# A change to a kernel

A Trainium2 kernel in Tile. Each change is traced through the code before it is run; then its result is given, and at the end why.

## The inputs

From the reference program:

~~~python
kernel_name = 'mk_prb_d1_jaxref_r4_ea2a1b'
~~~

The reference program's inputs, by name, type and shape:

~~~text
L0_attn_u: float32 [1, 2048, 1024]
L0_attn_Lambda_ri: float32 [64, 2]
L0_attn_p_ri: float32 [64, 2]
L0_attn_q_ri: float32 [64, 2]
L0_attn_Vc_ri: float32 [64, 64, 2]
L0_attn_Ct_ri: float32 [1, 64, 2]
L0_attn_Bp: float32 [64, 1]
L0_attn_D: float32 [1]
L0_attn_log_step: float32 [1]
L0_ffn_gate_Wq: int32 [2752, 512]
L0_ffn_up_Wq: int32 [2752, 512]
L0_ffn_down_Wq: int32 [1024, 1376]
L0_ffn_gate_scale: float32 [2752, 16]
L0_ffn_gate_zero: float32 [2752, 16]
L0_ffn_up_scale: float32 [2752, 16]
L0_ffn_up_zero: float32 [2752, 16]
L0_ffn_down_scale: float32 [1024, 43]
L0_ffn_down_zero: float32 [1024, 43]
~~~

## The kernel

This version passes the check below.

~~~python
import numpy as np
import concourse.bass as bass
from concourse import mybir
F16 = mybir.dt.float16
F32 = mybir.dt.float32
I32 = mybir.dt.int32
AF = mybir.ActivationFunctionType
ALU = mybir.AluOpType
PSUM = bass.MemoryType.PSUM
DRAM = bass.MemoryType.DRAM
P = 128
T = 2048
H = 1024
INTER = 2752
NPAIR = 10
NJ = 21
N_GRAN = 2 * NJ + 1 + 2 * NPAIR + 2
G_MIX = 2 * NJ
G_WD = G_MIX + 1
S4_AT = 8
BEHIND = {4: 12, 5: 15}
WD_AT = (4, 5, 6, 7, 12, 13, 14, 15, 16, 17)
XS_AT = range(10, 16)
XS_ORDER = (0, 1, 3, 4, 5, 7)
G_WP = G_WD + 2 * NPAIR
XS = 64.0
WS = 1024.0
HS = 4.0
KS = 64.0
EPS = 1e-5
OFF = np.array([64 * b + 2 * (31 - r) + n for b in range(2) for n in range(2) for r in range(32)])
PROD = {1: (0, 3), 2: (1, 1), 3: (6, 0), 4: (3, 6), 5: (2, 2), 6: (5, 5), 7: (4, 4)}
GROUPS = [(0, 4), (4, 7), (7, 10)]
class Engine:
    def __init__(self, tc, engine):
        self.tc, self.engine, self.pin = tc, engine, False
    def __getattr__(self, name):
        method = getattr(self.engine, name)
        def issue(*args, **kw):
            ins = method(*args, **kw)
            return self.tc.keep_in_program_order(ins) if self.pin else ins
        return issue
def build(nc, tc, x, xp, raw_d, sz_d, par_d, vct_d, tab_d, csrow_d, out):
    from contextlib import ExitStack
    es = ExitStack()
    with es:
        pool = lambda name, **k: es.enter_context(tc.tile_pool(name=name, **k))
        dr = pool("dr", bufs=1, space=DRAM)
        cst = pool("cst", bufs=1)
        u8 = pool("u8", bufs=14)
        hp_ = pool("h", bufs=10)
        hfp = pool("hf", bufs=3)
        psp = pool("ps", bufs=8, space=PSUM)
        XSP = [[dr.tile([P, 2, 4, 512], F16, name=f"XSP{c}{f}") for f in range(4)] for c in range(2)]
        HSP = [dr.tile([7, P, NPAIR, 1024], F16, name=f"HSP{c}") for c in range(2)]
        HPL = [dr.tile([P, 2, 3, 512], F16, name=f"HPL{c}") for c in range(2)]
        WDN = dr.tile([7, P, NPAIR, 1024], F16, name="WDN")
        WPN = dr.tile([P, 2, 2048], F16, name="WPN")
        KP = dr.tile([2, 1280], F16, name="KP")
        def htile(name):
            return hp_.tile([P, 512], F32, tag="h", name=name)
        def bank(name):
            return psp.tile([P, 512], F32, tag="ps", name=name)
        V, A = Engine(tc, nc.vector), Engine(tc, nc.scalar)
        SP, G, PE = Engine(tc, nc.sync), nc.gpsimd, nc.tensor
        warm = cst.tile([P, 1], F32, name="warm")
        G.memset(warm, 0.0)
        A.activation(warm, warm, AF.Silu)
        mhalf = cst.tile([P, 1], F32, name="mhalf")
        G.memset(mhalf, -0.5)
        xf = {}
        def xtile(cp, f):
            if (cp, f) not in xf:
                xf[cp, f] = u8.tile([P, 2, 4, 512], F16, tag="u8", name=f"x{cp}_{f}")
            return xf[cp, f]
        def split(dst, src):
            A.copy(dst[:, 0], src)
            V.tensor_tensor(dst[:, 1], src, dst[:, 0], ALU.subtract)
        def to_xt(cp, f, s, src):
            SP.dma_start_transpose(
                xtile(cp, f).rearrange("p a b c -> p (a b) c")[:, :, s * P : (s + 1) * P],
                src.rearrange("p a b -> p (a b)"),
            )
        def piece(name):
            return hfp.tile([P, 2, 2, 512], F16, tag="hf", name=name)
        xin = {}
        def fetch(*ts):
            for t in ts:
                xin[t] = u8.tile([P, 2048], F32, tag="u8", name=f"n{t}")
                SP.dma_start(xin[t][:, 0:1024], xp[t * P : (t + 1) * P, :])
        rs, los = {}, {}
        def norm_stat(t):
            st = cst.tile([P, 2, 6], F32, tag="st", bufs=3, name=f"st{t}")
            for i in range(2):
                V.bn_stats(st[:, i, :], xin[t][:, 512 * i : 512 * i + 512])
            mv = cst.tile([P, 2], F32, tag="mv", bufs=3, name=f"mv{t}")
            V.bn_aggr(mv, st)
            r = rs[t] = cst.tile([P, 2], F32, tag="rs", bufs=3, name=f"rs{t}")
            G.tensor_scalar(r[:, 0:1], mv[:, 1:2], EPS, XS**-2, ALU.add, ALU.mult)
            G.tensor_tensor(r[:, 0:1], r[:, 0:1], mhalf, ALU.pow)
            G.tensor_scalar(r[:, 1:2], mv[:, 0:1], r[:, 0:1], -1.0, ALU.mult, ALU.mult)
        def halves(t):
            pc = xin[t][:, 1024:2048].bitcast(F16).rearrange("p (a b c) -> p a b c", a=2, b=2)
            return xin[t][:, 0:1024].rearrange("p (a b) -> p a b", a=2), pc
        def norm_hi(t):
            xv, pc = halves(t)
            A.activation(xv, xv, AF.Identity, bias=rs[t][:, 1:2], scale=rs[t][:, 0:1])
            A.copy(pc[:, :, 0], xv)
        def norm_lo(t):
            xv, pc = halves(t)
            los[t] = V.tensor_tensor(pc[:, :, 1], xv, pc[:, :, 0], ALU.subtract)
            cp, c, s = t // 8, t // 4 % 2, t % 4
            for i in range(2):
                to_xt(cp, (3, 1, 7, 0)[2 * c + i], s, pc[:, i])
        def norm(t):
            norm_stat(t)
            norm_hi(t)
            norm_lo(t)
        def combine(cp, half):
            ks = slice(2 * half, 2 * half + 2)
            hl = lambda f: [xtile(cp, f)[:, i, ks, :] for i in range(2)]
            a, c = (piece(f"{n}{cp}{half}").rearrange("p a b c -> p (a b c)").bitcast(F32)
                    .rearrange("p (a b) -> p a b", a=2) for n in ("ta", "tc"))
            def put(f, src):
                d = hl(f)
                A.copy(d[0], src)
                V.tensor_tensor(d[1], src, d[0], ALU.subtract)
            (h11, l11), (h12, l12), (h21, l21), (h22, l22) = (hl(f) for f in (3, 7, 1, 0))
            V.tensor_tensor(a, h12, h11, ALU.subtract)
            V.tensor_tensor(a, a, l12, ALU.add)
            V.tensor_tensor(a, a, l11, ALU.subtract)
            put(2, a)
            V.tensor_tensor(a, h22, a, ALU.subtract)
            V.tensor_tensor(a, a, l22, ALU.add)
            put(5, a)
            V.tensor_tensor(c, h21, a, ALU.subtract)
            V.tensor_tensor(c, c, l21, ALU.add)
            put(6, c)
            V.tensor_tensor(a, a, h11, ALU.subtract)
            V.tensor_tensor(a, a, l11, ALU.subtract)
            put(4, a)
        ea = ExitStack()
        with ea:
            poola = lambda name, **k: ea.enter_context(tc.tile_pool(name=name, **k))
            wfp = poola("wf", bufs=4)
            natp = poola("nat", bufs=2)
            dqp = poola("dq", bufs=2)
            rawt = {}
            def load_raw(gi):
                raw = dqp.tile([P, 16, 32], I32, tag="raw", name=f"raw{gi}")
                ld = SP if gi < 4 or gi == G_MIX else G
                ld.dma_start(raw, raw_d[gi].rearrange("p (a b) -> p a b", a=16))
                sz = dqp.tile([P, 2, 16], F32, tag="sz", bufs=4, name=f"sz{gi}")
                ld.dma_start(sz, sz_d[gi])
                return raw, sz
            def unpack(gi):
                raw, sz = load_raw(gi) if gi not in rawt else rawt.pop(gi)
                w = dqp.tile([P, 7, 256], F32, tag="w", bufs=2, name=f"w{gi}")
                wv = w.rearrange("p a b -> p (a b)")[:, 0:1024]
                q = wv.bitcast(I32).rearrange("p (a b c) -> p a b c", a=16, b=2)
                V.tensor_scalar(q[:, :, 0, :], raw, 4, 15, ALU.logical_shift_right, ALU.bitwise_and)
                V.tensor_scalar(q[:, :, 1, :], raw, 15, None, ALU.bitwise_and)
                return w, sz
            def scale_v(w, sz):
                w3 = w.rearrange("p a b -> p (a b)")[:, 0:1024].rearrange("p (a b) -> p a b", a=16)
                bc = lambda k: sz[:, k].unsqueeze(2).to_broadcast([P, 16, 64])
                V.tensor_tensor(w3, w3.bitcast(I32), bc(1), ALU.subtract)
                V.scalar_tensor_tensor(w3, w3, WS, bc(0), ALU.mult, ALU.mult)
            def scale_a(gi, w, sz):
                wv = w.rearrange("p a b -> p (a b)")
                sc = dqp.tile([P, 2, 16], F32, tag="sc", name=f"sc{gi}")
                G.tensor_scalar(sc[:, 0], sz[:, 0], WS, None, ALU.mult)
                G.tensor_tensor(sz[:, 1], sz[:, 1], sc[:, 0], ALU.mult)
                G.tensor_scalar(sc[:, 1], sz[:, 1], -1.0, None, ALU.mult)
                for g in range(16):
                    A.activation(
                        wv[:, 64 * g : 64 * g + 64], wv[:, 64 * g : 64 * g + 64].bitcast(I32), AF.Identity,
                        bias=sc[:, 1, g : g + 1], scale=sc[:, 0, g : g + 1],
                    )
            def dequant(gi, on_act=True):
                w, sz = unpack(gi)
                if on_act:
                    scale_a(gi, w, sz)
                else:
                    scale_v(w, sz)
                return w
            def factors(gi, w, b_side):
                op = ALU.subtract if b_side else ALU.add
                V.tensor_tensor(w[:, 4], w[:, 0], w[:, 2], ALU.subtract)
                V.tensor_tensor(w[:, 2], w[:, 2], w[:, 3], op)
                if b_side:
                    V.tensor_tensor(w[:, 5], w[:, 0], w[:, 2], ALU.subtract)
                else:
                    V.tensor_tensor(w[:, 5], w[:, 2], w[:, 0], ALU.subtract)
                V.tensor_tensor(w[:, 6], w[:, 1], w[:, 5], ALU.subtract)
                nat = natp.tile([P, 7, 2, 256], F16, tag="nat", name=f"nat{gi}")
                split(nat.rearrange("p f a b -> p a f b"), w)
                return nat
            def plain_hi(gi, w):
                nat = natp.tile([P, 2, 1024], F16, tag="nat", name=f"natp{gi}")
                A.copy(nat[:, 0], w.rearrange("p a b -> p (a b)")[:, :1024])
                return nat
            def plain_lo(nat, w):
                V.tensor_tensor(nat[:, 1], w.rearrange("p a b -> p (a b)")[:, :1024], nat[:, 0], ALU.subtract)
            def plain_t(gi, nat):
                pl, tag = (hfp, "hf") if gi == G_MIX else (wfp, "wf")
                wf = pl.tile([P, 16, P], F16, tag=tag, name=f"wf{gi}")
                last[0] = SP.dma_start_transpose(wf, nat.rearrange("p a b -> p (a b)"))
                return wf
            last = [None]
            def keep_x(cp, f):
                with tc.issue_after(last[0].ins):
                    SP.dma_start(XSP[cp][f], xf[cp, (3, 1, 7, 0)[f]])
            def load_w(j):
                r = []
                for gi in (2 * j, 2 * j + 1):
                    if gi in BEHIND:
                        with tc.issue_after(los[BEHIND[gi]].ins):
                            w, sz = unpack(gi)
                        scale_a(gi, w, sz)
                    else:
                        w = dequant(gi)
                    nat = factors(gi, w, False)
                    wf = wfp.tile([P, 28, P], F16, tag="wf", name=f"wf{gi}")
                    last[0] = SP.dma_start_transpose(wf, nat.rearrange("p a b c -> p (a b c)"))
                    r.append(wf)
                return r
            def load_wd(p):
                for kq in range(2):
                    gi = G_WD + 2 * p + kq
                    nat = factors(gi, dequant(gi), True)
                    SP.dma_start(
                        WDN[:, :, p, 512 * kq : 512 * kq + 512].rearrange("f p c -> p f c"),
                        nat.rearrange("p f a b -> p f (a b)"),
                    )
            def load_wp(i):
                gi = G_WP + i
                w = dequant(gi)
                nat = plain_hi(gi, w)
                plain_lo(nat, w)
                SP.dma_start(WPN[:, i, :], nat.rearrange("p a b -> p (a b)"))
            PASS = ((0, 0), (0, 1), (1, 0))
            def plain(ps, w, cp, c, by_tile=False):
                xt = [xtile(cp, f) for f in ((3, 1), (7, 0))[c]]
                for ts in [slice(s * P, s * P + P) for s in range(4)] if by_tile else [slice(0, 512)]:
                    for k in range(8):
                        for n, (wi, xi) in enumerate(PASS):
                            PE.matmul(ps[:, ts], w(k, wi), xt[k // 4][:, xi, k % 4, ts],
                                      start=(k == 0 and n == 0), stop=(k == 7 and n == 2))
            def mix(wm, cp, c, by_tile=False):
                ps = bank(f"mix{cp}{c}")
                plain(ps, lambda k, wi: wm[:, 8 * wi + k, :], cp, c, by_tile)
                return ps
            def mix_h(cp, c, ps):
                hi = slice(64, 128)
                sa = htile(f"msa{cp}{c}")
                A.activation(sa[hi], ps[0:64], AF.Silu, scale=1.0 / (XS * WS))
                V.scalar_tensor_tensor(sa[hi], ps[hi], HS / (XS * WS), sa[hi], ALU.mult, ALU.mult)
                pc = piece(f"mpc{cp}{c}")
                A.copy(pc[hi, 0, 0], sa[hi])
                V.tensor_tensor(pc[hi, 0, 1], sa[hi], pc[hi, 0, 0], ALU.subtract)
                SP.dma_start(HPL[cp][0:64, c, 2, :], pc[hi, 0, 0])
                SP.dma_start(HPL[cp][64:128, c, 2, :], pc[hi, 0, 1])
            slots = {}
            def gate_up(j, cp, wf):
                def prod(i, ps, start, stop):
                    fa, fb = PROD[i]
                    xt = xtile(cp, fb)
                    for kt in range(4):
                        for n, (wi, xi) in enumerate(PASS):
                            PE.matmul(
                                ps, wf[kt // 2][:, 4 * fa + 2 * wi + kt % 2, :], xt[:, xi, kt, :],
                                start=(start and kt == 0 and n == 0), stop=(stop and kt == 3 and n == 2),
                                skip_group_check=not start,
                            )
                nm = f"{j}_{cp}"
                isc = 1.0 / (XS * WS)
                bA, bB = bank("A" + nm), bank("B" + nm)
                prod(1, bA, True, True)
                u2 = htile("u2_" + nm)
                A.copy(u2, bA)
                prod(6, bB, True, True)
                V.tensor_tensor(u2, bB, u2, ALU.add)
                prod(2, bA, False, True)
                sa = htile("sa_" + nm)
                A.activation(sa, bA, AF.Silu, scale=isc)
                bC = bank("C" + nm)
                prod(7, bC, True, True)
                u3 = htile("u3_" + nm)
                V.tensor_tensor(u3, bC, u2, ALU.add)
                bD = bank("D" + nm)
                prod(5, bD, True, True)
                hb = htile("hb_" + nm)
                V.tensor_tensor(hb, bD, u3, ALU.add)
                prod(4, bC, False, True)
                ha = htile("ha_" + nm)
                V.tensor_tensor(ha, bC, u2, ALU.add)
                V.scalar_tensor_tensor(ha, ha, HS * isc, sa, ALU.mult, ALU.mult)
                prod(3, bD, False, True)
                V.tensor_tensor(u2, bD, u2, ALU.add)
                A.activation(u2, u2, AF.Silu, scale=isc)
                V.scalar_tensor_tensor(hb, hb, HS * isc, u2, ALU.mult, ALU.mult)
                finish_h(j, cp, ha, hb)
            def gate_up_plain(j, cp, c, wf):
                nm = f"{j}_{cp}{c}"
                isc = 1.0 / (XS * WS)
                bg, bu = bank("g" + nm), bank("u" + nm)
                for m, ps in ((0, bg), (1, bu)):
                    plain(ps, lambda k, wi: wf[k % 4 // 2][:, 8 * wi + 4 * m + k // 4 * 2 + k % 2, :], cp, c)
                h = htile("h_" + nm)
                A.activation(h, bg, AF.Silu, scale=isc)
                V.scalar_tensor_tensor(h, bu, HS * isc, h, ALU.mult, ALU.mult)
                return h
            def finish_h(j, cp, ha, hb):
                nm = f"{j}_{cp}"
                if j == NJ - 1:
                    pc = piece("hpl" + nm)
                    split(pc[:, 0], ha)
                    split(pc[:, 1], hb)
                    SP.dma_start(HPL[cp][:, :, 0:2, :], pc)
                    return
                if j % 2 == 0:
                    slots[cp] = (ha, hb)
                    return
                s0, s2 = slots.pop(cp)
                s1, s3 = ha, hb
                pr = j // 2
                def emit(f0, srcs):
                    pc = piece(f"hf{nm}_{f0}")
                    for i, s in enumerate(srcs):
                        split(pc[:, i], s)
                    n = len(srcs)
                    SP.dma_start(
                        HSP[cp][f0 : f0 + n, :, pr, :].rearrange("f p c -> p f c"),
                        pc[:, :n].rearrange("p f a b -> p f (a b)"),
                    )
                emit(0, (s0, s1))
                s4 = htile("s4_" + nm)
                V.tensor_tensor(s4, s0, s2, ALU.subtract)
                V.tensor_tensor(s2, s2, s3, ALU.add)
                V.tensor_tensor(s0, s2, s0, ALU.subtract)
                V.tensor_tensor(s1, s1, s0, ALU.subtract)
                emit(5, (s0, s1))
                emit(2, (s2, s3))
                emit(4, (s4,))
            s4p = cst.tile([P, 208], F32, name="s4p")
            sm, wx, cf, tmp = s4p[:, 0:32], s4p[:, 32:36], s4p[:, 36:44], s4p[:, 44:46]
            sv = s4p[:, 48:112].rearrange("p (a b) -> p a b", a=8)
            w12 = s4p[:, 112:208].rearrange("p (a b) -> p a b", a=12)
            sgn, ebase = sm[:, 26:27], sm[:, 27:28]
            def s4_coefficients():
                vct = dqp.tile([P, 512], F32, tag="raw", name="s4v")
                SP.dma_start(sm[:, 0:28], par_d)
                SP.dma_start(vct[0:64, 0:257], vct_d)
                G.tensor_scalar(sm[:, 30:31], sm[:, 25:26], -1.0, None, ALU.mult)
                G.tensor_tensor(sm[:, 31:32], ebase, sm[:, 30:31], ALU.pow)
                G.tensor_scalar(sm[:, 28:29], sm[:, 31:32], 2.0, None, ALU.mult)
                G.tensor_scalar(sm[:, 29:31], sm[:, 16:18], -1.0, None, ALU.mult)
                pb = bank("s4b")
                PE.matmul(pb[:, 0:1], vct[0:64, 0:128], vct[0:64, 256:257], start=True, stop=True)
                PE.matmul(pb[:, 1:2], vct[0:64, 128:256], vct[0:64, 256:257], start=True, stop=True)
                V.tensor_tensor(wx[:, 0:1], pb[:, 0:1], sgn, ALU.mult)
                V.tensor_tensor(wx[:, 1:2], sm[:, 22:23], sgn, ALU.mult)
                V.tensor_copy(wx[:, 2:3], pb[:, 1:2])
                V.tensor_copy(wx[:, 3:4], sm[:, 23:24])
                for a in range(2):
                    ur, ui = sm[:, 18 + 2 * a : 19 + 2 * a], sm[:, 19 + 2 * a : 20 + 2 * a]
                    V.tensor_scalar(tmp, wx[:, 2:4], ui, None, ALU.mult)
                    V.scalar_tensor_tensor(cf[:, 2 * a : 2 * a + 2], wx[:, 0:2], ur, tmp, ALU.mult, ALU.add)
                    V.tensor_scalar(tmp, wx[:, 0:2], ui, None, ALU.mult)
                    V.scalar_tensor_tensor(cf[:, 4 + 2 * a : 6 + 2 * a], wx[:, 2:4], ur, tmp, ALU.mult, ALU.subtract)
            def s4_cauchy(qt):
                work = natp.tile([P, 4, 256], F32, tag="nat", name=f"s4n{qt}")
                cs, sn, di, d2 = (work[:, i] for i in range(4))
                SP.dma_start(cs, csrow_d[0, 256 * qt : 256 * qt + 256].partition_broadcast(P))
                SP.dma_start(sn, csrow_d[1, 256 * qt : 256 * qt + 256].partition_broadcast(P))
                V.tensor_scalar(sn, sn, sm[:, 28:29], None, ALU.mult)
                V.scalar_tensor_tensor(di, cs, sm[:, 30:31], sn, ALU.mult, ALU.add)
                V.tensor_scalar(cs, cs, sm[:, 29:30], None, ALU.mult)
                V.tensor_tensor(d2, di, di, ALU.mult)
                V.tensor_tensor(sn, cs, cs, ALU.mult)
                V.tensor_tensor(d2, d2, sn, ALU.add)
                V.reciprocal(d2, d2)
                V.tensor_tensor(sn[0:64], cs[0:64], d2[0:64], ALU.mult)
                V.scalar_tensor_tensor(sn[64:128], di[64:128], -1.0, d2[64:128], ALU.mult, ALU.mult)
                rr = sn.rearrange("p (a b) -> p b a", b=8)
                ps = bank(f"s4s{qt}")
                rows = slice(32 * qt, 32 * qt + 32)
                for l1 in range(8):
                    PE.matmul(ps[rows, 8 * l1 : 8 * l1 + 8], rr[:, l1, :], cf, start=True, stop=True)
                V.tensor_copy(s4p[rows, 48:112], ps[rows, 0:64])
            def s4_kernel():
                big = dqp.tile([P, 1280], F32, tag="w", name="s4a")
                tab, tab2, z = big[:, 0:512], big[:, 512:784], big[:, 784:1168]
                SP.dma_start(tab, tab_d[0])
                SP.dma_start(tab2[0:8], tab_d[1, 0:8, 0:272])
                co, si = sm[:, 0:8], sm[:, 8:16]
                S = lambda i: sv[:, :, i]
                W = lambda i: w12[:, i, :]
                tt = V.tensor_tensor
                M, AD, SB = ALU.mult, ALU.add, ALU.subtract
                tt(W(0), S(1), S(2), M)
                tt(W(2), S(5), S(6), M)
                tt(W(0), W(0), W(2), SB)
                tt(W(1), S(1), S(6), M)
                tt(W(2), S(5), S(2), M)
                tt(W(1), W(1), W(2), AD)
                tt(W(0), W(0), co, M)
                tt(W(1), W(1), co, M)
                tt(W(3), S(3), co, M)
                V.tensor_scalar(W(3), W(3), 1.0, None, AD)
                tt(W(4), S(7), co, M)
                tt(W(5), W(3), W(3), M)
                tt(W(2), W(4), W(4), M)
                tt(W(5), W(5), W(2), AD)
                V.reciprocal(W(5), W(5))
                tt(W(6), W(0), W(3), M)
                tt(W(2), W(1), W(4), M)
                tt(W(6), W(6), W(2), AD)
                tt(W(6), W(6), W(5), M)
                tt(W(6), S(0), W(6), SB)
                tt(W(7), W(1), W(3), M)
                tt(W(2), W(0), W(4), M)
                tt(W(7), W(7), W(2), SB)
                tt(W(7), W(7), W(5), M)
                tt(W(7), S(4), W(7), SB)
                tt(W(8), W(6), co, M)
                tt(W(2), W(7), si, M)
                tt(W(8), W(8), W(2), SB)
                tt(W(9), W(7), co, M)
                tt(W(2), W(6), si, M)
                tt(W(9), W(9), W(2), AD)
                py = bank("s4y")
                pk = py[0:8, 256:384]
                PE.matmul(py[0:8, 0:256], W(8), tab[:, 0:256], start=True, stop=False)
                PE.matmul(py[0:8, 0:256], W(9), tab[:, 256:512], start=False, stop=True)
                tc_, ts_ = tab2[0:8, 0:128], tab2[0:8, 128:256]
                yr, yi = py[0:8, 0:128], py[0:8, 128:256]
                zt = z[0:8, 256:384]
                tt(z[0:8, 0:128], yr, tc_, M)
                tt(zt, yi, ts_, M)
                tt(z[0:8, 0:128], z[0:8, 0:128], zt, SB)
                tt(z[0:8, 128:256], yr, ts_, M)
                tt(zt, yi, tc_, M)
                tt(z[0:8, 128:256], z[0:8, 128:256], zt, AD)
                PE.matmul(pk, tab2[0:8, 256:264], z[0:8, 0:128], start=True, stop=False)
                PE.matmul(pk, tab2[0:8, 264:272], z[0:8, 128:256], start=False, stop=True)
                k = z[:, 256:384]
                V.tensor_copy(k[0:8], pk)
                V.scalar_tensor_tensor(k[0:1, 0:1], sm[0:1, 24:25], KS, k[0:1, 0:1], M, AD)
                kh = cst.tile([8, 2, P], F16, tag="s4kh", name="s4kh")
                split(kh, k[0:8])
                zr = cst.tile([2, P], F16, tag="s4zr", name="s4zr")
                G.memset(zr, 0.0)
                SP.dma_start(KP[:, 0:128], zr)
                SP.dma_start(KP[:, 128:1152].rearrange("a (b c) -> b a c", b=8), kh)
            V.pin = A.pin = SP.pin = True
            fetch(0)
            rawt[G_MIX] = load_raw(G_MIX)
            fetch(1, 2)
            rawt[0] = load_raw(0)
            fetch(3)
            norm_stat(0)
            wq, sq = unpack(G_MIX)
            rawt[1] = load_raw(1)
            fetch(4)
            norm_hi(0)
            scale_v(wq, sq)
            norm_stat(1)
            natm = plain_hi(G_MIX, wq)
            norm_lo(0)
            plain_lo(natm, wq)
            wm = plain_t(G_MIX, natm)
            norm_hi(1)
            w0, s0 = unpack(0)
            norm_stat(2)
            norm_lo(1)
            fetch(5)
            rawt[2] = load_raw(2)
            norm_hi(2)
            w1, s1 = unpack(1)
            norm_stat(3)
            scale_v(w0, s0)
            norm_lo(2)
            rawt[3] = load_raw(3)
            fetch(6)
            norm_hi(3)
            scale_v(w1, s1)
            nat0 = plain_hi(0, w0)
            norm_lo(3)
            plain_lo(nat0, w0)
            wt = {0: [plain_t(0, nat0)]}
            fetch(7)
            nat1 = plain_hi(1, w1)
            norm_stat(4)
            plain_lo(nat1, w1)
            wt[0].append(plain_t(1, nat1))
            fetch(8)
            pm = mix(wm, 0, 0, by_tile=True)
            norm_hi(4)
            norm_stat(5)
            norm_hi(5)
            norm_lo(4)
            norm_stat(6)
            norm_hi(6)
            norm_lo(5)
            fetch(9)
            norm_stat(7)
            norm_hi(7)
            norm_lo(6)
            w2, s2 = unpack(2)
            scale_a(2, w2, s2)
            norm_lo(7)
            fetch(10, 11)
            w3, s3 = unpack(3)
            nat2 = plain_hi(2, w2)
            scale_v(w3, s3)
            plain_lo(nat2, w2)
            wt[1] = [plain_t(2, nat2)]
            nat3 = plain_hi(3, w3)
            plain_lo(nat3, w3)
            wt[1].append(plain_t(3, nat3))
            norm_stat(8)
            V.pin = A.pin = SP.pin = False
            fetch(12)
            mix_h(0, 0, pm)
            def norms(i0, i1):
                for i in range(i0, i1):
                    if i > 8:
                        norm_stat(i)
                    norm_hi(i)
                    norm_lo(i)
                    if i + 5 < 16:
                        fetch(i + 5)
            h0a = gate_up_plain(0, 0, 0, wt[0])
            mix_h(0, 1, mix(wm, 0, 1))
            finish_h(0, 0, h0a, gate_up_plain(0, 0, 1, wt[0]))
            norms(8, 12)
            h1a = gate_up_plain(1, 0, 0, wt[1])
            finish_h(1, 0, h1a, gate_up_plain(1, 0, 1, wt[1]))
            norms(12, 16)
            mix_h(1, 0, mix(wm, 1, 0))
            h0b = gate_up_plain(0, 1, 0, wt[0])
            mix_h(1, 1, mix(wm, 1, 1))
            finish_h(0, 1, h0b, gate_up_plain(0, 1, 1, wt[0]))
            wt[2] = load_w(2)
            keep_x(0, 2)
            combine(0, 0)
            combine(0, 1)
            wt[3] = load_w(3)
            keep_x(1, 2)
            combine(1, 0)
            combine(1, 1)
            h1b = gate_up_plain(1, 1, 0, wt[1])
            finish_h(1, 1, h1b, gate_up_plain(1, 1, 1, wt[1]))
            gate_up(2, 0, wt[2])
            gate_up(3, 0, wt[3])
            for j in range(2, NJ):
                if 3 <= j < NJ - 1:
                    wt[j + 1] = load_w(j + 1)
                if j > 3:
                    gate_up(j, 0, wt[j])
                if j in WD_AT:
                    load_wd(WD_AT.index(j))
                gate_up(j, 1, wt[j])
                if j == NJ - 2:
                    load_wp(0)
                    load_wp(1)
                if j in XS_AT:
                    keep_x(*divmod(XS_ORDER[j - XS_AT[0]], 4))
                if j == S4_AT:
                    s4_coefficients()
                elif S4_AT < j < S4_AT + 5:
                    s4_cauchy(j - S4_AT - 1)
                elif j == S4_AT + 5:
                    s4_kernel()
        bp = pool("b", bufs=1)
        band = bp.tile([P, 2, 1024], F16, name="band")
        for b in range(2):
            for n in range(2):
                p0 = 64 * b + 32 * n
                base = KP[:, 128 - 64 * b - 62 - n :]
                src = bass.AP(base.tensor, base.offset, [[2, 32], [base.ap[0][0], 2], [1, 1024]])
                SP.dma_start(band[p0 : p0 + 32], src)
        wp = bp.tile([P, 2, 2, 1024], F16, name="wp")
        SP.dma_start_transpose(
            wp.rearrange("p a b (c d) -> p (a b c) d", d=P), WPN.rearrange("p a b -> p (a b)")
        )
        osc = 1.0 / (HS * WS)
        def load_conv(cp):
            hpl = bp.tile([P, 2, 3, 512], F16, tag="hpl", bufs=1, name=f"hpl{cp}")
            SP.dma_start(hpl, HPL[cp])
            xc = []
            for c in range(2):
                for kh in range(2):
                    xt = bp.tile([P, 2, 4, 512], F16, tag="xc", bufs=4, name=f"xc{cp}{c}{kh}")
                    SP.dma_start(xt, XSP[cp][2 * c + kh])
                    xc.append(xt)
            return hpl, xc
        def load_factor(cp, i):
            fa, fb = PROD[i]
            wd, hh = [], []
            for g0, g1 in GROUPS:
                n = g1 - g0
                w = u8.tile([P, n, 2, 2, 256], F16, tag="u8", name=f"wd{cp}_{i}_{g0}")
                SP.dma_start_transpose(
                    w.rearrange("p n a b (c d) -> p (n a b c) d", d=P),
                    WDN[fb, :, g0:g1, :].rearrange("p n c -> p (n c)"),
                )
                wd.append(w)
                h = u8.tile([P, n, 2, 512], F16, tag="u8", name=f"hd{cp}_{i}_{g0}")
                SP.dma_start(h.rearrange("p n a b -> p n (a b)"), HSP[cp][fa, :, g0:g1, :])
                hh.append(h)
            return wd, hh
        PASS = ((0, 0), (0, 1), (1, 0))
        SEQ = (1, 2, 6, 7, 4, 5, 3)
        REST = {2: (0, 0), 4: (1, 0), 5: (1, 1), 3: (0, 1)}
        def product(ps, wd, hh, q, stop):
            for gi, (g0, g1) in enumerate(GROUPS):
                for n in range(g1 - g0):
                    for k, (hi, wi) in enumerate(PASS):
                        PE.matmul(
                            ps.rearrange("p (a b) -> p a b", a=2),
                            hh[gi][:, n, hi, q * P : (q + 1) * P], wd[gi][:, n, :, wi, :],
                            start=(g0 + n == 0 and k == 0), stop=(stop and g1 == NPAIR and n == g1 - g0 - 1 and k == 2),
                        )
        def rest(ps, hpl, xc, c, hh, q):
            again = (c, hh) == REST[5]
            ts = slice(q * P, (q + 1) * P)
            cols = slice(512 * hh, 512 * hh + 512)
            for hi, wi in PASS:
                PE.matmul(ps, hpl[:, c, hi, ts], wp[:, 0, wi, cols], start=False, stop=False, skip_group_check=again)
            PE.matmul(ps, hpl[:, c, 2, ts], wp[:, 1, 0, cols], start=False, stop=False, skip_group_check=again)
            PE.matmul(ps, hpl[0:64, c, 2, ts], wp[0:64, 1, 1, cols], start=False, stop=False, skip_group_check=again)
            nk = 8 if hh else 4
            for k in range(nk):
                c0 = max(0, P * k - 512 * hh)
                u0 = 512 * hh + c0 - P * k
                xt = xc[2 * c + k // 4]
                for n, (xi, bi) in enumerate(PASS):
                    PE.matmul(ps[:, c0:512], xt[:, xi, k % 4, ts], band[:, bi, u0 : u0 + 512 - c0],
                              start=False, stop=(k == nk - 1 and n == 2), skip_group_check=again)
        def finish(ps, u, cp, c, hh, q):
            t0 = 1024 * cp + 512 * c + P * q
            cols = slice(512 * hh, 512 * hh + 512)
            o = htile(f"o{cp}{c}{hh}{q}")
            SP.dma_start(o, x[t0 : t0 + P, cols])
            V.scalar_tensor_tensor(o, ps, osc, o, ALU.mult, ALU.add)
            V.scalar_tensor_tensor(o, u, osc, o, ALU.mult, ALU.add)
            SP.dma_start(out[t0 : t0 + P, cols], o)
        for cp in range(2):
            u2, u3 = {}, {}
            hpl = xc = None
            for i in SEQ:
                wd, hh = load_factor(cp, i)
                if i == 1:
                    hpl, xc = load_conv(cp)
                banks = {}
                for q in range(4):
                    ps = banks[q] = bank(f"o{cp}_{i}_{q}")
                    product(ps, wd, hh, q, i not in REST or i == 5)
                    if i in REST and i != 5:
                        rest(ps, hpl, xc, *REST[i], q)
                    if i == 1:
                        u2[q] = htile(f"v2_{cp}{q}")
                        A.copy(u2[q], ps)
                    elif i == 2:
                        finish(ps, u2[q], cp, 0, 0, q)
                    elif i == 6:
                        V.tensor_tensor(u2[q], ps, u2[q], ALU.add)
                    elif i == 7:
                        u3[q] = htile(f"v3_{cp}{q}")
                        V.tensor_tensor(u3[q], ps, u2[q], ALU.add)
                    elif i == 4:
                        finish(ps, u2[q] if False else u3[q], cp, 1, 0, q)
                    elif i == 5:
                        V.tensor_tensor(u2[q], ps, u2[q], ALU.add)
                    else:
                        finish(ps, u2[q], cp, 0, 1, q)
                if i == 5:
                    for q in range(4):
                        rest(banks[q], hpl, xc, *REST[5], q)
                        finish(banks[q], u3[q], cp, 1, 1, q)
def _blocks(a):
    n = a.shape[1] // P
    return a.reshape(a.shape[0], n, P)[:, :, OFF].reshape(a.shape[0], n * P)
def _packed(w):
    return w.reshape(w.shape[0], -1, 32)[:, :, ::-1]
def _granules(i):
    gq, uq, dq = (_packed(i[f"L0_ffn_{n}_Wq"]) for n in ("gate", "up", "down"))
    par = {n: (i[f"L0_ffn_{n}_scale"], i[f"L0_ffn_{n}_zero"]) for n in ("gate", "up", "down")}
    raw = np.empty((N_GRAN, P, 512), np.int32)
    sz = np.empty((N_GRAN, P, 2, 16), np.float32)
    def rows(n, q, r, kh, kq):
        g = slice(8 * kh + 4 * kq, 8 * kh + 4 * kq + 4)
        return q[r][:, g].reshape(P, 128), [a[r][:, g] for a in par[n]]
    for j in range(NJ):
        r = P * j + OFF
        for kq in range(2):
            b = [rows(n, q, r, kh, kq) for n, q in (("gate", gq), ("up", uq)) for kh in range(2)]
            raw[2 * j + kq] = np.concatenate([v[0] for v in b], 1)
            for k in range(2):
                sz[2 * j + kq, :, k] = np.concatenate([v[1][k] for v in b], 1)
    r = P * NJ + OFF[:64]
    raw[G_MIX] = np.concatenate([gq[r], uq[r]]).reshape(P, 512)
    for k in range(2):
        sz[G_MIX, :, k] = np.concatenate([par["gate"][k][r], par["up"][k][r]])
    for p in range(NPAIR):
        for kq in range(2):
            for s, (odd, hh) in enumerate(((1, 1), (1, 0), (0, 1), (0, 0))):
                for m in range(2):
                    r = P * (4 * hh + 2 * kq + m) + np.arange(P)
                    g = slice(4 * p + 2 * odd, 4 * p + 2 * odd + 2)
                    gi, c = G_WD + 2 * p + kq, 2 * s + m
                    raw[gi, :, 64 * c : 64 * c + 64] = dq[r][:, g].reshape(P, 64)
                    for k in range(2):
                        sz[gi, :, k, 2 * c : 2 * c + 2] = par["down"][k][r][:, g]
    for t, g in enumerate(((40, 41), (42, 42))):
        g = list(g)
        for hb in range(8):
            r = P * hb + np.arange(P)
            raw[G_WP + t, :, 64 * hb : 64 * hb + 64] = dq[r][:, g].reshape(P, 64)
            for k in range(2):
                sz[G_WP + t, :, k, 2 * hb : 2 * hb + 2] = par["down"][k][r][:, g]
    return raw, sz
def _tables():
    l = np.arange(H)
    csrow = np.stack([np.cos(np.pi * l / H), np.sin(np.pi * l / H)])
    a = np.arange(P)
    th = 2 * np.pi * np.outer(a, a) / P
    c, s = np.cos(th), np.sin(th)
    tab = np.zeros((2, P, 512))
    tab[0] = np.concatenate([c, s, -s, c], 1)
    tw = 2 * np.pi * np.outer(np.arange(8), a) / H
    d8 = 2 * np.pi * np.outer(np.arange(8), np.arange(8)) / 8
    tab[1, :8, :272] = np.concatenate(
        [np.cos(tw), np.sin(tw), np.cos(d8) * KS / H, -np.sin(d8) * KS / H], 1)
    small = np.zeros((P, 18))
    phi = np.pi * (np.arange(8)[None] + 8 * a[:, None]) / H
    small[:, 0:8], small[:, 8:16] = np.cos(phi), np.sin(phi)
    small[:64, 16], small[64:, 16] = 1, -1
    small[:, 17] = np.e
    return [v.astype(np.float32) for v in (csrow, tab, small)]
def kernel(**inputs):
    import concourse.bacc as _bacc
    import concourse.tile as _tile
    from concourse.bass_utils import run_bass_kernel_spmd as _run
    i = {k: np.asarray(v) for k, v in inputs.items()}
    x = i["L0_attn_u"].reshape(T, H)
    lam, p, q, vc = (i[f"L0_attn_{n}_ri"] for n in ("Lambda", "p", "q", "Vc"))
    ct = i["L0_attn_Ct_ri"].reshape(64, 2)
    both = lambda a: np.concatenate([a, a])
    raw, sz = _granules(i)
    csrow, tab, small = _tables()
    vr, vi = vc[..., 0].T, vc[..., 1].T
    wvec = np.stack([np.concatenate([p[:, 0], p[:, 1]]), np.concatenate([p[:, 1], p[:, 0]])], 1)
    dls = np.broadcast_to(np.concatenate([i["L0_attn_D"], i["L0_attn_log_step"]]), (P, 2))
    arrays = {
        "x": x,
        "xp": _blocks(x),
        "raw": raw,
        "sz": sz,
        "par": np.concatenate([small[:, 0:16], both(lam), both(np.concatenate([ct, q], 1)), wvec, dls, small[:, 16:18]], 1),
        "vct": np.concatenate([vr, vi, vi, vr, i["L0_attn_Bp"]], 1),
        "tab": tab,
        "csrow": csrow,
    }
    arrays = {k: np.ascontiguousarray(v) for k, v in arrays.items()}
    nc = _bacc.Bacc("TRN2", target_bir_lowering=False, num_devices=1)
    args = [
        nc.dram_tensor(f"in_{k}", a.shape, mybir.dt.from_np(a.dtype), kind="ExternalInput").ap()
        for k, a in arrays.items()
    ]
    out = nc.dram_tensor("out", (T, H), F32, kind="ExternalOutput").ap()
    with _tile.TileContext(nc, schedule_with_timeline_sim=True) as tc:
        build(nc, tc, *args, out)
    r = _run(nc, [{f"in_{k}": a for k, a in arrays.items()}], core_ids=[0])
    return r.results[0]["out"].reshape(1, T, H)
~~~

## The check

Each version is built for the chip and then run in the instruction-level simulator with its race detector on. The run must end, and the outputs must be finite and agree with the reference within bounds. A version can fail by a data race, a semaphore race, a deadlock, NaN or inf, wrong values, a read of memory that it has not written, or a refusal by the build. The simulator fills memory that was never written with NaN and refuses most reads of bytes that still belong to an earlier tile. Tile gives a tile its slot at its first write; tiles of one tag take their slots in the order in which the code first writes them, while other ready work may be reordered; a deadlock over slots is found when the kernel is built.

## Change 1, to the kernel above

~~~diff
--- before.py
+++ after.py
@@ -18,7 +18,7 @@
 G_MIX = 2 * NJ
 G_WD = G_MIX + 1
 S4_AT = 8
-BEHIND = {4: 12, 5: 15}
+BEHIND = {}
 WD_AT = (4, 5, 6, 7, 12, 13, 14, 15, 16, 17)
 XS_AT = range(10, 16)
 XS_ORDER = (0, 1, 3, 4, 5, 7)
@@ -203,10 +203,17 @@
             def plain_lo(nat, w):
                 V.tensor_tensor(nat[:, 1], w.rearrange("p a b -> p (a b)")[:, :1024], nat[:, 0], ALU.subtract)
             def plain_t(gi, nat):
-                pl, tag = (hfp, "hf") if gi == G_MIX else (wfp, "wf")
-                wf = pl.tile([P, 16, P], F16, tag=tag, name=f"wf{gi}")
-                last[0] = SP.dma_start_transpose(wf, nat.rearrange("p a b -> p (a b)"))
+                wf = wtile(gi)
+                last[0] = SP.dma_start_transpose(wf[:, 0:16, :], nat.rearrange("p a b -> p (a b)"))
                 return wf
+            def mix_t(nat):
+                for i in range(2):
+                    SP.dma_start_transpose(wtile(i)[:, 16:24, :], nat[:, i])
+            wft = {}
+            def wtile(gi):
+                if gi not in wft:
+                    wft[gi] = wfp.tile([P, 28, P], F16, tag="wf", name=f"wf{gi}")
+                return wft[gi]
             last = [None]
             def keep_x(cp, f):
                 with tc.issue_after(last[0].ins):
@@ -221,7 +228,7 @@
                     else:
                         w = dequant(gi)
                     nat = factors(gi, w, False)
-                    wf = wfp.tile([P, 28, P], F16, tag="wf", name=f"wf{gi}")
+                    wf = wtile(gi)
                     last[0] = SP.dma_start_transpose(wf, nat.rearrange("p a b c -> p (a b c)"))
                     r.append(wf)
                 return r
@@ -247,20 +254,20 @@
                         for n, (wi, xi) in enumerate(PASS):
                             PE.matmul(ps[:, ts], w(k, wi), xt[k // 4][:, xi, k % 4, ts],
                                       start=(k == 0 and n == 0), stop=(k == 7 and n == 2))
-            def mix(wm, cp, c, by_tile=False):
+            def mix(cp, c, by_tile=False):
                 ps = bank(f"mix{cp}{c}")
-                plain(ps, lambda k, wi: wm[:, 8 * wi + k, :], cp, c, by_tile)
+                plain(ps, lambda k, wi: wtile(wi)[:, 16 + k, :], cp, c, by_tile)
                 return ps
             def mix_h(cp, c, ps):
                 hi = slice(64, 128)
                 sa = htile(f"msa{cp}{c}")
                 A.activation(sa[hi], ps[0:64], AF.Silu, scale=1.0 / (XS * WS))
                 V.scalar_tensor_tensor(sa[hi], ps[hi], HS / (XS * WS), sa[hi], ALU.mult, ALU.mult)
-                pc = piece(f"mpc{cp}{c}")
-                A.copy(pc[hi, 0, 0], sa[hi])
-                V.tensor_tensor(pc[hi, 0, 1], sa[hi], pc[hi, 0, 0], ALU.subtract)
-                SP.dma_start(HPL[cp][0:64, c, 2, :], pc[hi, 0, 0])
-                SP.dma_start(HPL[cp][64:128, c, 2, :], pc[hi, 0, 1])
+                pc = htile(f"mpc{cp}{c}").bitcast(F16).rearrange("p (a b) -> p a b", a=2)
+                A.copy(pc[hi, 0], sa[hi])
+                V.tensor_tensor(pc[hi, 1], sa[hi], pc[hi, 0], ALU.subtract)
+                SP.dma_start(HPL[cp][0:64, c, 2, :], pc[hi, 0])
+                SP.dma_start(HPL[cp][64:128, c, 2, :], pc[hi, 1])
             slots = {}
             def gate_up(j, cp, wf):
                 def prod(i, ps, start, stop):
@@ -470,7 +477,7 @@
             natm = plain_hi(G_MIX, wq)
             norm_lo(0)
             plain_lo(natm, wq)
-            wm = plain_t(G_MIX, natm)
+            mix_t(natm)
             norm_hi(1)
             w0, s0 = unpack(0)
             norm_stat(2)
@@ -496,7 +503,7 @@
             plain_lo(nat1, w1)
             wt[0].append(plain_t(1, nat1))
             fetch(8)
-            pm = mix(wm, 0, 0, by_tile=True)
+            pm = mix(0, 0, by_tile=True)
             norm_hi(4)
             norm_stat(5)
             norm_hi(5)
@@ -533,20 +540,20 @@
                     if i + 5 < 16:
                         fetch(i + 5)
             h0a = gate_up_plain(0, 0, 0, wt[0])
-            mix_h(0, 1, mix(wm, 0, 1))
+            mix_h(0, 1, mix(0, 1))
             finish_h(0, 0, h0a, gate_up_plain(0, 0, 1, wt[0]))
             norms(8, 12)
+            combine(0, 0)
             h1a = gate_up_plain(1, 0, 0, wt[1])
+            norms(12, 16)
             finish_h(1, 0, h1a, gate_up_plain(1, 0, 1, wt[1]))
-            norms(12, 16)
-            mix_h(1, 0, mix(wm, 1, 0))
+            keep_x(0, 2)
+            combine(0, 1)
+            mix_h(1, 0, mix(1, 0))
             h0b = gate_up_plain(0, 1, 0, wt[0])
-            mix_h(1, 1, mix(wm, 1, 1))
+            wt[2] = load_w(2)
+            mix_h(1, 1, mix(1, 1))
             finish_h(0, 1, h0b, gate_up_plain(0, 1, 1, wt[0]))
-            wt[2] = load_w(2)
-            keep_x(0, 2)
-            combine(0, 0)
-            combine(0, 1)
             wt[3] = load_w(3)
             keep_x(1, 2)
             combine(1, 0)
~~~

### Trace

1. The hunks in order.
- `BEHIND = {}`: `load_w` always takes the `dequant(gi)` branch.
- `plain_t`, `mix_t`, `wtile`: the mix weights leave tag `hf` for columns 16:24 of `wf0` and `wf1`. All `wf` tiles are `[P, 28, P]` F16.
- `load_w` takes its tile from `wtile(gi)`.
- `mix` reads `wtile(wi)[:, 16 + k, :]`. `mix_h` takes its fp16 piece from tag `h` (10 slots) instead of `hf`.
- `mix_t(natm)` replaces `wm = plain_t(G_MIX, natm)`, and `mix(0, 0, ...)` loses `wm`.
- The unpinned schedule: `combine(0, 0)` moves ahead of `norms(12, 16)`, `combine(0, 1)` and `keep_x(0, 2)` follow `finish_h(1, 0, ...)`, and `load_w(2)` moves ahead of `mix(1, 1)`. Tags `u8`, `hf`, `wf`, `nat`, `h` and `ps` are among those touched.

2. `BEHIND`. `unpack` and `scale_a` run for granules 4 and 5 without the extra edge. Only an ordering hint goes; data dependencies remain. The `los` entries are still made and simply unread. This closes.

3. Mix weights. `natm` is `[P, 2, 1024]`, so `nat[:, i]` is 1024 columns and its transpose is 8 blocks of 128, which fits `[:, 16:24, :]`. Old index `8 * wi + k` was hi or lo by `wi`; the new one is tile `wi`, block `16 + k`, the same data. `plain_t(0, nat0)` and `plain_t(1, nat1)` fill 0:16, and `gate_up_plain` reaches at most 8 + 4 + 2 + 1 = 15. No block is read unwritten. The destination offset is 16·128·2 = 4096 bytes, a multiple of the 32 bytes that the Trainium skill asks of a DMA transpose in SBUF. The dtype is two bytes, and the issuer is SP as before. Slot size was already 28·128·2 = 7168 bytes, the maximum of the tag, so space does not grow. This closes.

4. `mix_h`. `htile` is `[P, 512]` F32, bitcast to 1024 F16, viewed `[P, 2, 512]`. `pc[hi, 0]` and `pc[hi, 1]` are written by `A.copy` and the V subtract before the two stores. Each is `[64, 512]`, the shape of the `HPL` slices. Tag `h` has 10 slots and few are live here (h0a, its partner, two temporaries). Closes.

5. `load_w(2)` ahead of `mix(1, 1)`. `wf` has four slots: wf0, wf1 (at `mix_t`), wf2, wf3. The transpose into `wf4` waits for every reader of `wf0`, including the later-coded `gate_up_plain(0, 1, 1, wt[0])`. Can that reader need `wf4`? It reads `wt[0]`, x1_7 and x1_0, banks and an `h` tile; none comes from `load_w(2)`. The pin is off (`V.pin = A.pin = SP.pin = False`), so other ready work may pass. No cycle from this move alone, provided that x1_7 and x1_0 get written.

6. That proviso leads to tag `u8`, 14 slots. The order of first writes, after the change, is:
- n0, n1, n2, n3, n4, x0_3, x0_1, n5, n6, n7, n8, x0_7, x0_0, n9, n10, n11, n12;
- `norms(8, 12)`: x1_3, x1_1, n13, n14, n15 (`if i + 5 < 16: fetch(i + 5)` for i = 8, 9, 10);
- `combine(0, 0)`: x0_2, x0_5, x0_6, x0_4 by `put(2..)`, `put(5..)`, `put(6..)`, `put(4..)`;
- `norms(12, 16)`: x1_7, x1_0, since t = 12 gives cp 1, c 1 and `(3, 1, 7, 0)[2 * c + i]` is 7, then 0;
- `combine(1, 0)`: x1_2, x1_5, x1_6, x1_4.

7. Which are live when `combine(0, 0)` has written its four? n0 to n11 can go, because their transposes target tiles already placed. Live: x0_3, x0_1, x0_7, x0_0 (4); x1_3, x1_1 (2); n12 to n15 (4); x0_2, x0_5, x0_6, x0_4 (4). That is exactly 14. n12 to n15 cannot go, since `to_xt` reads them into x1_7 and x1_0, which have no slot yet.

8. Can x1_7 obtain a slot? Candidate x0_7: it is not among the second entries of `PROD` (3, 1, 0, 6, 2, 5, 4), so `gate_up` does not read it. Its readers are `mix(0, 1)`, `gate_up_plain(0, 0, 1)`, `gate_up_plain(1, 0, 1)`, both `combine(0, *)` and `keep_x(0, 2)`. `combine(0, 1)` is coded after `norms(12, 16)`, but all its destinations have slots, and its `hf` pieces follow those of `finish_h(1, 0)`, which only split and store. `keep_x(0, 2)` follows `last[0]`, the transpose of wf3, already possible. So x0_7 is released and x1_7 takes its slot. The first shortage closes.

9. Can x1_0, next in order, obtain one? Live now: x0_3, x0_1, x0_0, x0_2, x0_5, x0_6, x0_4 (7); x1_3, x1_1, x1_7 (3); n12, n13, n14, n15 (4). Total 14 again.
- n12 to n15: each is read by the i = 1 transpose, `to_xt(cp, ..., s, pc[:, i])`, whose destination is x1_0. None is released before x1_0 is written.
- The seven x0 tiles: all are read by `gate_up(j, 0, wt[j])` for j = 2 to 20. Those need wf4 onwards, and wf4 needs wf0, held until `gate_up_plain(0, 1, 1, wt[0])`, which reads x1_0.
- x1_3, x1_1: read by `combine(1, 0)`, which also reads x1_0, and by later products.
- x1_7: read with x1_0 by `mix(1, 1)`.
Every holder waits on x1_0, and x1_0 waits for a holder. The cycle is closed with no dependence on timing.

10. Does the old order avoid it by the same count? There x1_7 and x1_0 came before `combine(0, 0)`: 6 + 4 live, plus 2 makes 12. The n tiles then drain before the four x0 products need slots. The later squeeze, x1_4 as a fifteenth tile, is met by release of x1_7: its last combine reads are the first ops of `combine(1, 1)`, using the third `hf` piece, and its plain products and `keep_x(1, 2)` need no x1_4. So 14 slots suffice there, consistent with the passing version.

11. Remaining places. `hf` loses the long-lived mix weights, so pieces have all three slots. `keep_x(1, 2)` still follows the transpose of wf7. Values, if they were reached, would be the same as before. No operand is illegal and no read is unwritten.

12. Weighing. The weight move and the piece move are sound. Moving `combine(0, 0)` ahead of `norms(12, 16)` places four long-lived tiles before x1_7 and x1_0 while four n tiles wait on those two. One slot can be recovered and two are needed. The forecast is a slot deadlock on `u8`, with the first write of x1_0 never placed, found when the kernel is built.

Verdict before the run: it deadlocks (chance of passing: 4 in 100).

### Result

The version deadlocked.

~~~text
DeadlockException: Deadlock detected!
Tile x1_0_730 (needed by I-731, InstDmaTransposeAnt from kernel.py::40) is waiting for a slot of tag 'u8' of pool 'u8' (bufs=14); all of that tag's slots are held by n12_436, n13_592, n14_608, n15_624, x0_0_350, x0_1_154, x0_2_645, x0_3_152, x0_4_660, x0_5_650, x0_6_655, x1_1_590, x1_3_588, x1_7_728.
Tile wf4_994 (needed by I-995, InstDmaTransposeAnt from kernel.py::40) is waiting for a slot of tag 'wf' of pool 'wf' (bufs=4); all of that tag's slots are held by wf0_157, wf1_159, wf2_420, wf3_425.
Tile raw10_1904 (needed by I-1905, InstDMACopy from kernel.py::152) is waiting for a slot of tag 'raw' of pool 'dq' (bufs=2); all of that tag's slots are held by raw8_1702, raw9_1738.
Tile nat6_1149 (needed by I-1150, InstTensorCopy from kernel.py::40) is waiting for a slot of tag 'nat' of pool 'nat' (bufs=2); all of that tag's slots are held by nat4_991, nat5_1027.
Tile w8_1706 (needed by I-1707, InstTensorScalarPtr from kernel.py::40) is waiting for a slot of tag 'w' of pool 'dq' (bufs=2); all of that tag's slots are held by w6_1122, w7_1158.
Tile sc10_1911 (needed by I-1912, InstTensorScalarPtr from kernel.py::172) is waiting for a slot of tag 'sc' of pool 'dq' (bufs=2); all of that tag's slots are held by sc8_1709, sc9_1745.
Tile sz12_2254 (needed by I-2255, InstDMACopy from kernel.py::154) is waiting for a slot of tag 'sz' of pool 'dq' (bufs=4); all of that tag's slots are held by sz10_1906, sz11_1942, sz43_2081, sz44_2116.
If the tiles on a line above must be live at the same time, raise bufs= for their tag or give some of them another tag.
  line 782, in kernel: with _tile.TileContext(nc, schedule_with_timeline_sim=True) as tc:
~~~

## Trying a fix

Steps 9 and 12 found this: the message's `x1_0_730` waits on the 14 `u8` slots they count, from n12_436 to x1_7_728; wf4_994 follows from it. The moved `combine(0, 0)` is at fault; a repair must write x1_7 and x1_0 before its four products.

~~~diff
--- before.py
+++ after.py
@@ -544,7 +544,7 @@
             finish_h(0, 0, h0a, gate_up_plain(0, 0, 1, wt[0]))
             norms(8, 12)
-            combine(0, 0)
             h1a = gate_up_plain(1, 0, 0, wt[1])
             norms(12, 16)
+            combine(0, 0)
             finish_h(1, 0, h1a, gate_up_plain(1, 0, 1, wt[1]))
             keep_x(0, 2)
~~~

Four x0, four x1 and n12 to n15 make 12 tiles; x0_2 and x0_5 make 14, and x0_6 and x0_4 take slots of drained n tiles. Later x1_4 needs x1_7 released: `combine(1, 1)` reads it through the third `hf` piece, and `keep_x(1, 2)` needs only wf7, whose slot waits for plain products. None needs x1_4. The remaining risk is a fault in the new `wf` or `h` use that the build hid. Chance of passing: 88 in 100.

The patched version passed the check.

The run confirms that writing x1_7 and x1_0 before the products of `combine(0, 0)` removes the deadlock; nothing was run on a chip. The patch cures the fault, giving up only that block's place ahead of `h1a = gate_up_plain(1, 0, 0, wt[1])` and `norms(12, 16)`. The cause's "must" is too strong: the message also offers "raise bufs=", though here a fifteenth `u8` slot would first need space freed in another pool. In the forecast, "needs only wf7" is false: `keep_x(1, 2)` also reads x1_7, so waits for its transposes.

## Why change 1 failed

The deciding rule is that tiles of one tag are first written in the order of the code, into `bufs=14` slots, and that a slot comes free only after the last use of its tile. The order of first writes comes from the stated check, and the 14 slots from `u8 = pool("u8", bufs=14)`. Other ready work may pass, but not a first write of the same tag. Before the change, `norms(12, 16)` stood ahead of `combine(0, 0)`, so the staging tiles could drain before the long-lived products asked for slots.

On a chip. The build stops while the instructions are being ordered, so no program exists and nothing reaches a chip.

The trace in hindsight. Steps 6 to 9 decided it. The holder list equals step 9's, tile for tile. The first run settles step 8: x1_7 did obtain a slot, and x0_7 is absent from the holders. The passing run bears out step 5: `load_w(2)` still stands ahead of `mix(1, 1)` in the patched version and makes no cycle there. The patched version also keeps the move of the mix weights and of the fp16 pieces, and its values passed.

To carry over. When a change moves first writes or last uses of tiles that share a tag, list the first writes in code order and count live tiles at each. Ask at every shortage which holder can finish without the tile still waiting.
